# A change to a kernel

A Trainium2 kernel in raw Bass. Each change is traced through the code before it is run; then its result is given, and at the end why.

## The inputs

From the reference program:

~~~python
kernel_name = 'mk_audio_tower_d4_tok_audfeat512_r4_7ce488'
~~~

The reference program's inputs, by name, type and shape:

~~~text
x: float32 [4, 750, 128]
L0_tok_weight: float32 [128, 384]
L0_tok_bias: float32 [128]
L0_attn_expand: float32 [128, 544]
L0_attn_project: float32 [256, 128]
L0_attn_position_bias_mult: float32 []
L0_ffn_gfc1_w: float32 [128, 128]
L0_ffn_gfc1_b: float32 [128]
L0_ffn_gfc2_w: float32 [8, 128]
L0_ffn_gfc2_b: float32 [8]
L0_ffn_W1: float32 [512, 128]
L0_ffn_b1: float32 [512]
L0_ffn_W2: float32 [128, 512]
L0_ffn_b2: float32 [128]
L0_ffn_ln_g: float32 [128]
L0_ffn_ln_b: float32 [128]
L0_ffn_tv_W1: float32 [8, 512, 128]
L0_ffn_tv_b1: float32 [8, 512]
L0_ffn_tv_W2: float32 [8, 128, 512]
L0_ffn_tv_b2: float32 [8, 128]
L0_ffn_tv_ln_g: float32 [8, 128]
L0_ffn_tv_ln_b: float32 [8, 128]
L1_attn_Wq: float32 [128, 128]
L1_attn_bq: float32 [128]
L1_attn_Wk: float32 [128, 128]
L1_attn_bk: float32 [128]
L1_attn_Wv: float32 [128, 128]
L1_attn_bv: float32 [128]
L1_attn_Wo: float32 [128, 128]
L1_attn_bo: float32 [128]
L1_ffn_gate_Wk: float32 [128, 128]
L1_ffn_gate_bk: float32 [128]
L1_ffn_expert_queries: float32 [8, 128]
L1_ffn_Wqkv: float32 [8, 384, 128]
L1_ffn_bqkv: float32 [8, 384]
L1_ffn_Wo: float32 [8, 128, 128]
L1_ffn_bo: float32 [8, 128]
L1_ffn_g1: float32 [8, 128]
L1_ffn_be1: float32 [8, 128]
L1_ffn_W1: float32 [8, 512, 128]
L1_ffn_bf1: float32 [8, 512]
L1_ffn_W2: float32 [8, 128, 512]
L1_ffn_bf2: float32 [8, 128]
L1_ffn_g2: float32 [8, 128]
L1_ffn_be2: float32 [8, 128]
L2_attn_Wq: float32 [128, 128]
L2_attn_Wk: float32 [128, 128]
L2_attn_Wv: float32 [128, 128]
L2_attn_W1: float32 [16, 256]
L2_attn_b1: float32 [16]
L2_attn_W2: float32 [1, 16]
L2_attn_b2: float32 [1]
L2_ffn_attn_w: float32 [128, 1]
L2_ffn_attn_b: float32 [1]
L2_ffn_gate_w: float32 [128, 8]
L2_ffn_gate_b: float32 [8]
L2_ffn_w1: float32 [8, 128, 512]
L2_ffn_b1: float32 [8, 512]
L2_ffn_w2: float32 [8, 512, 128]
L2_ffn_b2: float32 [8, 128]
L3_attn_Wq: float32 [1024, 128]
L3_attn_Wk: float32 [1024, 128]
L3_attn_Wv: float32 [1024, 128]
L3_attn_Wo: float32 [128, 1024]
L3_ffn_gate_w: float32 [128, 8]
L3_ffn_gate_b: float32 [8]
L3_ffn_w1: float32 [8, 128, 256]
L3_ffn_b1: float32 [8, 256]
L3_ffn_w2: float32 [8, 256, 128]
L3_ffn_b2: float32 [8, 128]
~~~

## The kernel

This version passes the check below. Parts that the changes do not touch are left out, as marked.

~~~python
from contextlib import ExitStack, contextmanager
# ... lines 2 to 8 stand in the diff
XY = mybir.AxisListType.XY
B, T_IN, D = 4, 750, 128
CONTEXT = 3
T = T_IN - CONTEXT + 1
P = 128
NT = (T + P - 1) // P
TP = NT * P
H0 = 3 * P
HALVES = ((0, H0), (H0, T))
E = 8
QK0 = 16
HD = D // E
F = 512
FT = F // P
F3 = 256
WINDOW = 128
PAD = WINDOW // 2
TPAD = TP + 2 * PAD
# ... lines 27 to 35 stand in the diff
W4_UP, W4_DOWN, W4_BIAS, W4_END = 0, 256, 512, 514
CONST = [
    ("ident", P), ("ones", P), ("onehot8", 8), ("rank8", 8),
# ... lines 39 to 42 left out
    ("rope_cos", T), ("rope_sin", T), ("v1", P), ("o1", P), ("band", 2 * P),
    ("gate_k", P), ("gate_kb", 1), ("queries", 8),
    ("q2", P), ("k2", P), ("v2", P), ("hq2", P), ("hk2", P), ("b1_2", 1), ("w2_2", 1),
# ... lines 46 to 53 stand in the diff
    for name, width in parts:
        out[name] = (at, width)
        at += width
    return out, at
CONST_AT, CONST_END = offsets(CONST)
ROWS_AT, ROWS_END = offsets(ROWS)
SEMAPHORES = [
    "loop_entered", "consts_loaded", "decay_ready", "setup_done", "x_loaded", "x_free", "h_free", "h_stored", "wts_free", "wts_loaded0", "wts_loaded1",
    "operand_ready",
    "feat_ready", "feat_done",
    "tok_ready", "tok_done_v", "tok_done_a",
    "turned0", "turned1", "copied0", "copied1",
# ... lines 66 to 71 stand in the diff
class Tally:
    def __init__(self, engine, per_turn):
        self.engine, self.per_turn, self.n, self.loops = engine, per_turn, {}, []
    def now(self, name):
        value = self.n.get(name, 0)
        for register, loop in self.loops:
            per = self.per_turn.get((self.engine, loop, name), 0)
            if per:
                value = register * per + value
        return value
    def take(self, name, count=1):
        self.n[name] = self.n.get(name, 0) + count
        return self.now(name)
    @contextmanager
    def loop(self, eng, name, turns, entered):
        before = dict(self.n)
        eng.sem_inc(entered, 1)
        with eng.Fori(0, turns) as i:
            self.loops.append((i, name))
            yield i
            self.loops.pop()
        for key, n in list(self.n.items()):
            per = n - before.get(key, 0)
            self.per_turn[(self.engine, name, key)] = per
            self.n[key] = before.get(key, 0) + turns * per
def key_tiles(n):
    return list(range((n + P - 1) // P))
class Attention:
    def __init__(self, units, keys, scale, mask=None, additive=False):
        self.units, self.keys, self.scale, self.mask, self.additive = units, keys, scale, mask, additive
def causal_keys(tile):
# ... lines 103 to 111 stand in the diff
    with ExitStack() as ctx:
        def sb(name, shape, dt=F32):
            return ctx.enter_context(nc.sbuf_tensor(name, shape, dt))
        S = {name: ctx.enter_context(nc.semaphore(name)) for name in SEMAPHORES}
        ps = ctx.enter_context(nc.psum_tensor("ps", [P, 8, 512], F32))
# ... lines 117 to 119 left out
        wts = sb("wts", [P, 2, W1_END])
        wrow = sb("wrow", [P, 2, 7 * P])
        xT = sb("xT", [P, TP + CONTEXT - 1])
        h = sb("h", [P, NT, D])
        xn = sb("xn", [P, NT, D])
        x1 = sb("x1", [P, NT, D])
        y = sb("y", [P, NT, D])
        att = sb("att", [P, NT, D])
        xnT = sb("xnT", [P, TPAD])
# ... lines 129 to 135 stand in the diff
        probs = sb("probs", [P, 2, TP])
        probsT = sb("probsT", [P, 6, P])
# ... lines 138 to 148 left out
        rtotal = sb("rtotal", [P, 2])
        half_sum = sb("half_sum", [P, 2])
# ... lines 151 to 156 stand in the diff
        lnb = sb("lnb", [P, P])
        pool_w = sb("pool_w", [P, P])
# ... lines 159 to 161 left out
        pick = sb("pick", [P, NT, 8])
        cand = sb("cand", [P, NT, 8])
# ... lines 164 to 169 stand in the diff
        def R(name):
            at, width = ROWS_AT[name]
            return rows[:, at:at + width]
        ident, ones = C("ident"), C("ones")
        xT_ = xnT[:, PAD:PAD + TP]
        onerow = const[0:1, CONST_AT["ones"][0]:CONST_AT["ones"][0] + P]
        def row(ap):
            return ap[0:1]
        def tile_of(ap, t):
            return ap[:, t * P:(t + 1) * P]
        def flat(ap):
            return ap[:, :, :].rearrange("p t d -> p (t d)")
        def wrow_of(k, r):
# ... lines 183 to 188 stand in the diff
            n = spec.keys(u)
            if spec.mask == "band":
                return C("band")
            at = CONST_AT[spec.mask][0] + (NT - 1 - u % NT) * P
# ... lines 193 to 195 left out
        def _(sp):
            n = Tally("sync", per_turn)
# ... lines 198 to 203 stand in the diff
                sp.dma_start(wts[:, k, 0:src.shape[2]], src[at, :, :]).then_inc(S[f"wts_loaded{k}"], 16)
# ... lines 205 to 214 stand in the diff
                            load(src, srow, pair * 2 + k, k)
                sp.wait_ge(S["wts_free"], n.now("wts_free") + 2)
# ... lines 217 to 219 left out
                sp.dma_start(A["out"][b, full:T, :], h[0:T - full, NT - 1, :]).then_inc(S["h_stored"], 16)
                sp.wait_ge(S["h_stored"], n.take("h_stored", 32))
                sp.sem_inc(S["h_free"], 1)
        @block.gpsimd
        def _(pool):
# ... lines 225 to 227 left out
            def power(times):
                for _ in range(times):
                    pool.wait_ge(S["var_ready"], n.take("var_ready"))
# ... lines 231 to 239 stand in the diff
            def turn(src):
                pe.wait_ge(S["operand_ready"], n.take("operand_ready"))
                for half in range(2):
                    for t in range(3):
                        mm = pe.transpose(ps[:, 4 + half, t * P:(t + 1) * P], src[:, 3 * half + t, :], ident)
                    mm.then_inc(S[f"turned{half}"], 1)
                for half in range(2):
                    pe.wait_ge(S[f"copied{half}"], n.take(f"copied{half}"))
            def feat(blocks, rhs):
                base = n.now("feat_done")
                i = 0
                for w in blocks:
                    m = w.shape[1]
                    for lo, hi in HALVES:
                        if i >= 4:
                            pe.wait_ge(S["feat_done"], base + (i - 3))
                        pe.matmul(ps[0:m, i % 4, 0:hi - lo], w, rhs[:, lo:hi], start=True, stop=True)\
                            .then_inc(S["feat_ready"], 1)
                        i += 1
                pe.wait_ge(S["feat_done"], n.take("feat_done", i))
            def tok(tiles, products, done, width=D):
                base = n.now(done)
                for t in range(tiles):
                    if t >= 4:
                        pe.wait_ge(S[done], base + (t - 3))
                    terms = products(t)
                    for i, (lhs, rhs) in enumerate(terms):
                        mm = pe.matmul(ps[:, 4 + t % 4, 0:width], lhs, rhs, start=(i == 0), stop=(i == len(terms) - 1))
                    mm.then_inc(S["tok_ready"], 1)
                pe.wait_ge(S[done], n.take(done, tiles))
            def attention(spec, query, key, value, dv):
                def scores(u):
                    keys = spec.keys(u)
                    width = keys if keys <= 512 else keys // 2
                    parts = range(keys // width)
                    for a in parts:
                        mm = pe.matmul(ps[:, 2 * (u % 2) + a, 0:width], query(u), key(u)[:, a * width:(a + 1) * width],
# ... lines 277 to 286 left out
                    else:
                        mm.then_inc(S["scores_ready"], 1)
                def spread_out(u):
                    pe.wait_ge(S["probs_ready"], n.take("probs_ready"))
                    tiles = key_tiles(spec.keys(u))
                    for half in range(2):
                        for j in tiles[3 * half:3 * half + 3]:
                            mm = pe.transpose(ps[:, 4 + half, (j % 3) * P:(j % 3 + 1) * P],
                                              probs[:, u % 2, j * P:(j + 1) * P], ident)
                        if tiles[3 * half:]:
                            mm.then_inc(S[f"turned{half}"], 1)
                def weigh(u):
                    tiles = key_tiles(spec.keys(u))
                    for j in tiles:
                        if j % 3 == 0:
                            pe.wait_ge(S[f"copied{j // 3}"], n.take(f"copied{j // 3}"))
                        mm = pe.matmul(ps[:, 6 + u % 2, 0:dv], probsT[:, j, :], value(u, j),
                                       start=(j == 0), stop=(j == len(tiles) - 1))
                    mm.then_inc(S["heads_ready"], 1)
                scores(0)
                scores(1)
                for u in range(spec.units):
                    spread_out(u)
# ... lines 310 to 315 stand in the diff
                tw = C("tok_w")
                tok(NT, lambda t: [(onerow, row(R("tok_b")))] +
                    [(xT[:, t * P + i:(t + 1) * P + i], tw[:, i * P:(i + 1) * P]) for i in range(CONTEXT)], "tok_done_v")
# ... lines 319 to 331 left out
                pe.matmul(ps[:, 4, 0:8], spread[:, :], C("gfc2"), start=True, stop=True).then_inc(S["tok_ready"], 1)
# ... lines 333 to 339 left out
                tok(NT + 1, lambda t: [(vrow[:, t * P:(t + 1) * P], row(R("bv1"))), (tile_of(xnT, t), C("v1"))],
                    "tok_done_v")
                pe.wait_ge(S["operand_ready"], n.take("operand_ready"))
                attention(LAYER1, lambda u: tile_of(QT[:, 0, :], u), lambda u: keyT[:, u * P:(u + 2) * P],
                          lambda u, j: V[:, u + j, :], D)
                turn(att)
                tok(NT, lambda t: [(onerow, row(R("bo1"))), (tile_of(attT, t), C("o1"))], "tok_done_v")
# ... lines 347 to 372 stand in the diff
                feat([C("hq2")], QT[:, 0, :])
                feat([C("hk2")], KT[:, 0, :])
# ... lines 375 to 380 left out
                pe.matmul(ps[:, 4, 0:8], spread[:, :], C("gate_w2"), start=True, stop=True).then_inc(S["tok_ready"], 1)
                pe.wait_ge(S["tok_done_v"], n.take("tok_done_v"))
                with n.loop(pe, "l2", E // 2, S["loop_entered"]):
                    for k in range(2):
                        w = wts[:, k, :]
                        pe.wait_ge(S[f"wts_loaded{k}"], n.take(f"wts_loaded{k}", 32))
# ... lines 387 to 391 left out
                with n.loop(pe, "l3", E // 2, S["loop_entered"]):
                    for k in range(2):
                        w = wts[:, k, :]
                        pe.wait_ge(S[f"wts_loaded{k}"], n.take(f"wts_loaded{k}", 16))
                        feat([w[:, W3_Q:W3_Q + P], w[:, W3_K:W3_K + P]], xT_)
                        tok(NT, lambda t: [(tile_of(xT_, t), w[:, W3_V:W3_V + P])], "tok_done_v")
# ... lines 398 to 400 left out
                        tok(NT, lambda t: [(tile_of(attT, t), w[:, W3_O:W3_O + P])], "tok_done_v")
                turn(xn)
                tok(NT, lambda t: [(onerow, row(R("gate_b3"))), (tile_of(xT_, t), C("gate_w3"))], "tok_done_v", 8)
                with n.loop(pe, "l4", E // 2, S["loop_entered"]):
                    for k in range(2):
                        w = wts[:, k, :]
                        pe.wait_ge(S[f"wts_loaded{k}"], n.take(f"wts_loaded{k}", 32))
# ... lines 408 to 412 left out
        def _(act):
            n = Tally("scalar", per_turn)
            def turned(dst):
                act.wait_ge(S["turned1"], n.take("turned1"))
                act.activation(dst[:, H0:T], ps[:, 5, 0:T - H0], ACT.Copy).then_inc(S["copied1"], 1)
            def feat(blocks):
                i = 0
                for func, dst, opts in blocks:
                    for half, (lo, hi) in enumerate(HALVES):
                        act.wait_ge(S["feat_ready"], n.take("feat_ready"))
                        more = {"accum_out": half_sum[:, half:half + 1]} if "sums" in opts else {}
                        act.activation(dst[:, lo:hi], ps[0:dst.shape[0], i % 4, 0:hi - lo], func,
                                       bias=opts.get("bias", 0.0), **more).then_inc(S["feat_done"], 1)
                        i += 1
            def gelu_rows(dst):
                for t in range(NT):
                    act.wait_ge(S["tok_ready"], n.take("tok_ready"))
                    act.activation(dst[:, t, :], ps[:, 4 + t % 4, 0:D], ACT.Gelu).then_inc(S["tok_done_a"], 1)
            def attention(spec):
# ... lines 432 to 438 left out
                def exponentials(u):
                    act.wait_ge(S["max_ready"], n.take("max_ready"))
                    keys = spec.keys(u)
                    src = masked[:, u % 2, 0:keys] if spec.mask else scores_ap(u, keys)
                    dst = probs[:, u % 2, 0:keys] if spec.mask else cut(probs[:, u % 2, 0:keys], keys)
                    act.activation(dst, src, ACT.Exp, bias=neg_top[:, u % 2:u % 2 + 1],
                                   scale=1.0 if spec.mask else spec.scale,
# ... lines 446 to 464 left out
                            tanh_layer(u + 2)
                        exponentials(u + 2)
# ... lines 467 to 473 stand in the diff
                turned(xT_)
                feat([(ACT.Copy, QT[0:QK0, 0, :], {}), (ACT.Copy, KT[0:QK0, 0, :], {}),
                      (ACT.Copy, hid[:, 0, :], {}), (ACT.Gelu, hid[:, 1, :], {})])
                for t in range(NT):
                    act.wait_ge(S["tok_ready"], n.take("tok_ready"))
                    act.activation(y[:, t, :], ps[:, 4 + t % 4, P:2 * P], ACT.Gelu)
                    act.activation(V[:, t, :], ps[:, 4 + t % 4, 0:P], ACT.Copy).then_inc(S["tok_done_a"], 1)
# ... lines 481 to 493 left out
                turned(attT)
                n.take("tok_ready", NT)
                turned(xT_)
# ... lines 497 to 514 stand in the diff
                feat([(ACT.Identity, hid[:, 3, :], {"bias": C("b1_2")})])
                feat([(ACT.Copy, hid[:, 2, :], {})])
                attention(LAYER2)
# ... lines 518 to 546 left out
        def _(v):
            n = Tally("vector", per_turn)
            def over(ap, tiles, width):
                return ap.unsqueeze(1).to_broadcast([P, tiles, width])
            def ready():
                v.drain().then_inc(S["operand_ready"], 1)
            def norm(src, dst):
                for t in range(NT):
                    v.bn_stats(stats[:, t, :], src[:, t, :])
                v.drain()
                for t in range(NT):
                    v.bn_aggr(mv[:, t, :], stats[:, t, :])
                v.drain()
                v.tensor_scalar(var[:, :], mv[:, :, 1], EPS, None, ALU.add).then_inc(S["var_ready"], 1)
                v.wait_ge(S["rstd_ready"], n.take("rstd_ready"))
                for t in range(NT):
                    v.tensor_scalar(dst[:, t, :], src[:, t, :], mv[:, t, 0:1], rstd[:, t:t + 1],
                                    ALU.subtract, ALU.mult)
                v.drain()
            def turned(dst):
                v.wait_ge(S["turned0"], n.take("turned0"))
                v.tensor_copy(dst[:, 0:H0], ps[:, 4, 0:H0]).then_inc(S["copied0"], 1)
            def tok(tiles, use, done=True):
                for t in range(tiles):
                    v.wait_ge(S["tok_ready"], n.take("tok_ready"))
                    use(t, ps[:, 4 + t % 4, :]).then_inc(S["tok_done_v"], 1)
            def keep_values(t, product):
# ... lines 574 to 576 left out
            def attention(spec, dst):
                def peak(u):
# ... lines 579 to 589 left out
                        v.tensor_scalar(top[:, i:i + 1], top[:, i:i + 1], R("b2_2"), None, ALU.add)
                        v.drain()
                        v.tensor_tensor(neg_top[:, i:i + 1], R("b2_2"), top[:, i:i + 1], ALU.subtract)\
                            .then_inc(S["max_ready"], 1)
                    else:
                        v.tensor_scalar(neg_top[:, i:i + 1], top[:, i:i + 1], -1.0 if spec.mask else -spec.scale,
                                        None, ALU.mult).then_inc(S["max_ready"], 1)
                def copy_half(u):
                    tiles = min(3, len(key_tiles(spec.keys(u))))
                    v.wait_ge(S["turned0"], n.take("turned0"))
                    v.tensor_copy(flat(probsT[:, 0:tiles, :]), ps[:, 4, 0:tiles * P]).then_inc(S["copied0"], 1)
                def divide(u):
                    v.reciprocal(rtotal[:, u % 2:u % 2 + 1], total[:, u % 4:u % 4 + 1])
                    v.drain()
                    v.wait_ge(S["heads_ready"], n.take("heads_ready"))
# ... lines 605 to 614 left out
            def gating(tiles, over_all):
# ... lines 616 to 635 left out
                step(v.tensor_tensor(L2, L, wide(M), ALU.subtract).then_inc(S["logits_ready"], 1))
# ... lines 637 to 646 left out
                step(v.tensor_tensor(PK, PK, CD, ALU.add))
                step(v.tensor_tensor(EX, EX, PK, ALU.mult))
                over_sum(gates[:, :, 0:tiles].rearrange("p e t -> p t e"), EX, EX, 1e-9 if over_all else 0.0)
# ... lines 650 to 664 stand in the diff
                    v.drain()
                    if e:
# ... lines 667 to 672 stand in the diff
            v.sem_inc(S["x_free"], 1)
            v.sem_inc(S["wts_free"], 2)
            with n.loop(v, "batch", B, S["loop_entered"]):
# ... lines 676 to 682 left out
                v.wait_ge(S["feat_done"], n.take("feat_done", 8))
                v.tensor_tensor(hid[:, 2, 0:T], hid[:, 0, 0:T], hid[:, 1, 0:T], ALU.mult)
                n.take("tok_ready", NT)
                v.wait_ge(S["tok_done_a"], n.take("tok_done_a", NT))
# ... lines 687 to 698 left out
                v.wait_ge(S["feat_done"], n.take("feat_done", 2))
# ... lines 700 to 703 left out
                v.wait_ge(S["tok_ready"], n.take("tok_ready"))
                v.tensor_tensor(g8[:, :], ps[:, 4, 0:8], R("gfc2_b"), ALU.add)
# ... lines 706 to 725 left out
                v.tensor_tensor(flat(h), flat(h), flat(y), ALU.add)
                v.drain()
                norm(h, xn)
# ... lines 729 to 734 stand in the diff
                    v.drain()
                    v.tensor_tensor(dst, masked[:, 0, 0:T], masked[:, 1, 0:T], ALU.add)
# ... lines 737 to 746 left out
                turned(xT_)
                n.take("feat_done", 2)
                tok(NT, lambda t, product: v.tensor_scalar(lg[:, t, :], product[:, 0:8], float(D) ** -0.5, None,
# ... lines 750 to 786 stand in the diff
                n.take("feat_done", 4)
                tok(NT, keep_values)
                v.wait_ge(S["feat_done"], n.take("feat_done", 4))
# ... lines 790 to 794 left out
                v.tensor_reduce(hqb[:, :], pairs, X, ALU.add).then_inc(S["query_part_ready"], 1)
# ... lines 796 to 802 left out
                v.wait_ge(S["feat_done"], n.take("feat_done", 2))
                v.tensor_reduce(pooled[:, 0:1], hid[:, 0, 0:T], X, ALU.max)
                v.drain()
                v.tensor_scalar(pooled[:, 0:1], pooled[:, 0:1], R("pool_b"), None, ALU.add)
                v.drain()
                v.tensor_tensor(pooled[:, 1:2], R("pool_b"), pooled[:, 0:1], ALU.subtract)\
# ... lines 809 to 819 left out
                tok(1, lambda t, product: v.tensor_tensor(lg[:, 0, :], product[:, 0:8], R("gate_b2"), ALU.add))
                v.drain()
                gating(1, True)
                with n.loop(v, "l2", E // 2, S["loop_entered"]) as pair:
                    for k in range(2):
# ... lines 825 to 827 left out
                        v.wait_ge(S["tok_done_a"], n.take("tok_done_a", NT))
                        v.scalar_tensor_tensor(flat(h), flat((y, x1)[k]), gcol[:, 0:1], flat(h), ALU.mult, ALU.add)
                        v.drain().then_inc(S["wts_free"], 1)
# ... lines 831 to 833 left out
                with n.loop(v, "l3", E // 2, S["loop_entered"]):
                    for k in range(2):
# ... lines 836 to 841 left out
                        v.drain().then_inc(S["wts_free"], 1)
# ... lines 843 to 848 left out
                with n.loop(v, "l4", E // 2, S["loop_entered"]) as pair:
                    for k in range(2):
# ... lines 851 to 854 left out
                        v.drain().then_inc(S["wts_free"], 1)
def _layout(a):
# ... lines 857 to 860 left out
    def columns(b, tiles):
        return b.reshape(tiles, P).T
# ... lines 863 to 874 left out
    const = {
# ... lines 876 to 898 left out
        "hq2": np.tile(a["L2_attn_W1"][:, :D].T, (1, 8)), "hk2": np.tile(a["L2_attn_W1"][:, D:].T, (1, 8)),
        "b1_2": np.tile(a["L2_attn_b1"], 8)[:, None], "w2_2": np.tile(a["L2_attn_W2"][0], 8)[:, None],
        "pool_w": a["L2_ffn_attn_w"], "gate_w2": a["L2_ffn_gate_w"], "gate_w3": a["L3_ffn_gate_w"],
    }
# ... lines 903 to 924 stand in the diff
        "const": np.concatenate([const[name].reshape(P, width) for name, width in CONST], 1),
# ... lines 926 to 931 stand in the diff
                                        columns(a["L2_ffn_b1"][e], FT)], 1) for e in range(E)]),
        "l2_rows": a["L2_ffn_b2"],
        "l3": np.stack([np.concatenate([a[f"L3_attn_W{c}"][e * D:(e + 1) * D].T for c in "qkv"] +
# ... lines 935 to 954 left out
~~~

## The check

Each version is built for the chip and then run in the instruction-level simulator with its race detector on. The run must end, and the outputs must be finite and agree with the reference within bounds. A version can fail by a data race, a semaphore race, a deadlock, NaN or inf, wrong values, a read of memory that it has not written, or a refusal by the build. The simulator fills memory that was never written with NaN and refuses most reads of bytes that still belong to an earlier tile.

## Change 1, to the kernel above

~~~diff
--- before.py
+++ after.py
@@ -2,7 +2,7 @@
 import concourse.bass as bass
 from concourse import mybir
 F32 = mybir.dt.float32
-I32 = mybir.dt.int32
+BF16 = mybir.dt.bfloat16
 ALU = mybir.AluOpType
 ACT = mybir.ActivationFunctionType
 X = mybir.AxisListType.X
@@ -27,9 +27,9 @@
 EPS = 1e-5
 MERGE = 0.03
 FAR = -1.0e30
-W1_Q, W1_K, W1_V, W1_O, W1_UP, W1_DOWN = 0, 256, 512, 640, 768, 1280
-W1_BIAS = 1792
-W1_END = W1_BIAS + 8
+W1_Q, W1_K, W1_V, W1_O, W1_UP, W1_DOWN = 0, 128, 256, 384, 512, 1024
+W1_BIAS = 1536
+W1_END = W1_BIAS + 6
 R_BV, R_BO, R_BF2, R_G1, R_BE1, R_G2, R_BE2 = range(7)
 W2_UP, W2_DOWN, W2_BIAS, W2_END = 0, 512, 1024, 1028
 W3_Q, W3_K, W3_V, W3_O, W3_END = 0, 128, 256, 384, 512
@@ -46,8 +46,8 @@
     ("pool_w", 1), ("gate_w2", 8), ("gate_w3", 8),
 ]
 ROWS = [
-    ("tok_b", P), ("mult", 1), ("gfc2_b", 8), ("b2", P), ("tv_b2", E * P), ("ln_g", P), ("tv_ln_g", E * P),
-    ("ln_b", P), ("tv_ln_b", E * P), ("bv1", P), ("bo1", P), ("b2_2", 1), ("pool_b", 1), ("gate_b2", 8), ("gate_b3", 8),
+    ("tok_b", P), ("mult", 1), ("gfc2_b", 8), ("b2", P), ("tv_b2", E * P), ("ln_g", P),
+    ("ln_b", P), ("bv1", P), ("bo1", P), ("b2_2", 1), ("pool_b", 1), ("gate_b2", 8), ("gate_b3", 8),
 ]
 def offsets(parts):
     at, out = 0, {}
@@ -66,6 +66,11 @@
     "var_ready", "rstd_ready",
     "scores_ready", "max_ready", "probs_ready", "heads_ready",
     "hidden_ready", "hidden_used",
+    "expert_q_ready", "parts_ready", "stacks_loaded",
+    "peak_ready", "peak_done",
+    "shift_split",
+    "ring_ready", "ring_done",
+    "head_done",
     "query_part_ready",
     "logits_ready", "exps_ready",
 ]
@@ -103,9 +108,28 @@
     return min((tile + 1) * P, T)
 LAYER0 = Attention(NT, lambda u: causal_keys(u % NT), 0.25, "rel")
 LAYER1 = Attention(NT, lambda u: 2 * P, float(D) ** -0.5, "band")
-EXPERT = Attention(E * NT, lambda u: T, float(HD) ** -0.5)
 LAYER2 = Attention(NT, lambda u: T, 1.0, additive=True)
 LAYER3 = Attention(NT, lambda u: causal_keys(u % NT), float(D) ** -0.5, "causal")
+Q_PARTS, K_PARTS = (0, 0, 1, 0, 1, 2), (0, 1, 0, 2, 1, 0)
+STACK = len(Q_PARTS) * HD
+SHIFT = 2
+AHEAD = 9
+PT_RING = 4
+def expert_steps():
+    units, lag = E * NT, 2
+    for m in range(AHEAD):
+        yield "peak", m
+        if m == NT:
+            yield "shift", 0
+    for n in range(units + lag):
+        if n < units:
+            yield "scores", n
+        if n + AHEAD < units:
+            yield "peak", n + AHEAD
+        if n % NT == 4 and n // NT + 1 < E:
+            yield "shift", n // NT + 1
+        if n >= lag:
+            yield "weigh", n - lag
 def cut(ap, n):
     return ap if n <= 512 else ap.rearrange("p (a n) -> p a n", a=2)
 def audio_tower(nc, A, per_turn):
@@ -129,7 +153,6 @@
         attT = sb("attT", [P, TP])
         QT = sb("QT", [P, 2, TP])
         KT = sb("KT", [P, 2, TP])
-        keyT = sb("keyT", [P, TPAD])
         V = sb("V", [P, NT + 1, D])
         hid = sb("hid", [P, FT, TP])
         masked = sb("masked", [P, 2, TP])
@@ -151,6 +174,14 @@
         pooled = sb("pooled", [P, 4])
         spread = sb("spread", [P, P])
         g8 = sb("g8", [P, 8])
+        parts = sb("parts", [P, 2, 3, TP], BF16)
+        q_stack = sb("q_stack", [P, E, TP], BF16)
+        k_stack = sb("k_stack", [STACK + SHIFT, E, TP], BF16)
+        identb = sb("identb", [P, P], BF16)
+        V17 = sb("V17", [P, NT, E, HD + 1])
+        peaks = sb("peaks", [P, 2, NT])
+        peaks2 = sb("peaks2", [P, 2, NT, SHIFT], BF16)
+        rsum = sb("rsum", [P, NT])
         add_w = sb("add_w", [P, 2 * P])
         hqb = sb("hqb", [P, TP // 8])
         lng = sb("lng", [P, P])
@@ -164,6 +195,7 @@
         m1 = sb("m1", [P, NT])
         gates = sb("gates", [P, 8, NT])
         gcol = sb("gcol", [P, NT])
+        keyT = q_stack[:, :, :].rearrange("p e t -> p (e t)").bitcast(F32)[:, 0:TPAD]
         def C(name):
             at, width = CONST_AT[name]
             return const[:, at:at + width]
@@ -183,6 +215,10 @@
             return wrow[:, k, r * P:(r + 1) * P]
         def scores_ap(u, n):
             return ps[:, 2 * (u % 2), 0:n] if n <= 512 else ps[:, 2 * (u % 2):2 * (u % 2) + 2, 0:n // 2]
+        def probsT_ring(n):
+            return (probs, masked)[n % PT_RING // 2][:, n % 2, :]
+        def keys_in(j):
+            return min(P, T - j * P)
         def tanh_ring(g):
             return hid[:, g % 4, :] if g % 4 < 2 else masked[:, g % 4 - 2, :]
         def mask_ap(spec, u):
@@ -198,6 +234,8 @@
             sp.dma_start(const[:, :], A["const"]).then_inc(S["consts_loaded"], 16)
             sp.dma_start(rows[:, :], A["rows"].broadcast_to([P, ROWS_END])).then_inc(S["consts_loaded"], 16)
             sp.dma_start(tv[:, :, :], A["tv"]).then_inc(S["consts_loaded"], 16)
+            sp.dma_start(flat(hid)[:, 0:2 * E * P], A["merge_rows"].broadcast_to([P, 2 * E * P]))\
+                .then_inc(S["consts_loaded"], 16)
             sp.sem_inc(S["h_free"], 1)
             def load(src, srow, at, k):
                 sp.wait_ge(S["wts_free"], n.take("wts_free"))
@@ -205,10 +243,25 @@
                 if srow is not None:
                     sp.dma_start(wrow[:, k, 0:srow.shape[1]], srow[at, :].partition_broadcast(P))\
                         .then_inc(S[f"wts_loaded{k}"], 16)
+            def stacks():
+                sp.wait_ge(S["parts_ready"], n.take("parts_ready"))
+                for i, (stack, order) in enumerate(((q_stack, Q_PARTS), (k_stack, K_PARTS))):
+                    for g, part in enumerate(order):
+                        sp.dma_start(stack[g * HD:(g + 1) * HD, :, 0:T],
+                                     parts[:, i, part, 0:T])\
+                            .then_inc(S["stacks_loaded"], 16)
             with n.loop(sp, "batch", B, S["loop_entered"]) as b:
                 sp.wait_ge(S["x_free"], n.take("x_free"))
                 sp.dma_start(xT[:, 0:T_IN], A["xT"][b, :, :]).then_inc(S["x_loaded"], 16)
-                for stage, src, srow in (("l1", A["l1"], A["l1_rows"]), ("l2", A["l2"], A["l2_rows"]),
+                load(A["l1"], A["l1_rows"], 0, 0)
+                load(A["l1"], A["l1_rows"], 1, 1)
+                stacks()
+                with n.loop(sp, "l1", E // 2 - 1, S["loop_entered"]) as pair:
+                    for k in range(2):
+                        stacks()
+                        load(A["l1"], A["l1_rows"], pair * 2 + (k + 2), k)
+                stacks()
+                for stage, src, srow in (("l2", A["l2"], A["l2_rows"]),
                                          ("l3", A["l3"], None), ("l4", A["l4"], A["l4_rows"])):
                     with n.loop(sp, stage, E // 2, S["loop_entered"]) as pair:
                         for k in range(2):
@@ -231,9 +284,9 @@
                     pool.tensor_tensor(rstd[:, :], var[:, :], minus_half[:, :], ALU.pow).then_inc(S["rstd_ready"], 1)
             with n.loop(pool, "batch", B, S["loop_entered"]):
                 power(6)
-                with n.loop(pool, "l1", E // 2, S["loop_entered"]):
+                with n.loop(pool, "l1", E // 2 - 1, S["loop_entered"]):
                     power(4)
-                power(4)
+                power(4 + 4)
         @block.tensor
         def _(pe):
             n = Tally("tensor", per_turn)
@@ -310,6 +363,58 @@
                     if u + 2 < spec.units:
                         scores(u + 2)
                     weigh(u)
+            def expert_attention():
+                ring0, peak0, head0 = n.now("ring_done"), n.now("peak_done"), n.now("head_done")
+                entry = {}
+                pe.wait_ge(S["stacks_loaded"], n.take("stacks_loaded", 2 * len(Q_PARTS) * 16))
+                def bank():
+                    i = len(entry)
+                    if i >= 3:
+                        pe.wait_ge(S["ring_done"], ring0 + (i - 2))
+                    return ps[:, i % 3, :]
+                for what, n_ in expert_steps():
+                    head, j = n_ // NT, n_ % NT
+                    if what == "peak":
+                        if n_ >= 2:
+                            pe.wait_ge(S["peak_done"], peak0 + (n_ - 1))
+                        m = keys_in(j)
+                        for a in range(2):
+                            mm = pe.matmul(ps[0:m, 3 + 2 * (n_ % 2) + a, 0:T // 2],
+                                           q_stack[0:STACK, head, j * P:j * P + m],
+                                           k_stack[0:STACK, head, a * T // 2:(a + 1) * T // 2], start=True, stop=True)
+                        mm.then_inc(S["peak_ready"], 1)
+                    elif what == "shift":
+                        pe.wait_ge(S["shift_split"], n.take("shift_split"))
+                        for half in range(2):
+                            out = bank()
+                            for t in range(3):
+                                mm = pe.matmul(out[STACK:STACK + SHIFT, t * P:(t + 1) * P],
+                                               peaks2[:, n_ % 2, 3 * half + t, :], identb[:, :], start=True, stop=True)
+                            mm.then_inc(S["ring_ready"], 1)
+                            entry[("shift", n_, half)] = len(entry)
+                    elif what == "scores":
+                        if j == 0:
+                            pe.wait_ge(S["ring_done"], ring0 + (entry[("shift", head, 1)] + 1))
+                        m = keys_in(j)
+                        for half, (lo, hi) in enumerate(HALVES):
+                            out = bank()
+                            pe.matmul(out[0:m, 0:hi - lo], k_stack[:, head, j * P:j * P + m], q_stack[0:STACK + SHIFT, head, lo:hi],
+                                      start=True, stop=True).then_inc(S["ring_ready"], 1)
+                            entry[("scores", n_, half)] = len(entry)
+                    else:
+                        pe.wait_ge(S["ring_done"], ring0 + (entry[("scores", n_, 1)] + 1))
+                        if j == 0 and head >= 1:
+                            pe.wait_ge(S["head_done"], head0 + head)
+                        m = keys_in(j)
+                        for t in range(NT):
+                            mm = pe.matmul(ps[:, 7, t * 32:t * 32 + HD + 1], probsT_ring(n_)[0:m, t * P:(t + 1) * P],
+                                           V17[0:m, j, head, :], start=(j == 0 and t == 0), stop=(j == NT - 1),
+                                           skip_group_check=True)
+                        if j == NT - 1:
+                            mm.then_inc(S["heads_ready"], 1)
+                n.take("ring_done", len(entry))
+                n.take("peak_done", E * NT)
+                n.take("head_done", E)
             pe.wait_ge(S["setup_done"], 1)
             with n.loop(pe, "batch", B, S["loop_entered"]):
                 pe.wait_ge(S["x_loaded"], n.take("x_loaded", 16))
@@ -347,26 +452,33 @@
                 turn(xn)
                 feat([C("gate_k")], xT_)
                 tok(NT, lambda t: [(tile_of(hid[:, 0, :], t), C("queries"))], "tok_done_v", 8)
-                with n.loop(pe, "l1", E // 2, S["loop_entered"]):
-                    for k in range(2):
-                        w = wts[:, k, :]
-                        pe.wait_ge(S[f"wts_loaded{k}"], n.take(f"wts_loaded{k}", 32))
-                        feat([w[:, W1_Q + i * P:W1_Q + (i + 1) * P] for i in range(4)], xT_)
-                        tok(NT, lambda t: [(onerow, row(wrow_of(k, R_BV))), (tile_of(xT_, t), w[:, W1_V:W1_V + P])],
-                            "tok_done_v")
-                        def head(ap, u):
-                            q = 32 * ((u // NT) % 4)
-                            return ap[q:q + HD, (u // NT) // 4, :]
-                        attention(EXPERT, lambda u: tile_of(head(QT, u), u % NT), lambda u: head(KT, u),
-                                  lambda u, j: V[:, j, (u // NT) * HD:(u // NT + 1) * HD], HD)
-                        turn(att)
-                        tok(NT, lambda t: [(onerow, row(wrow_of(k, R_BO))), (tile_of(attT, t), w[:, W1_O:W1_O + P])],
-                            "tok_done_v")
-                        turn(x1)
-                        feat([w[:, W1_UP + f * P:W1_UP + (f + 1) * P] for f in range(FT)], attT)
-                        tok(NT, lambda t: [(onerow, row(wrow_of(k, R_BF2)))] +
-                            [(tile_of(hid[:, f, :], t), w[:, W1_DOWN + f * P:W1_DOWN + (f + 1) * P]) for f in range(FT)],
-                            "tok_done_a")
+                def project(k):
+                    w = wts[:, k, :]
+                    pe.wait_ge(S[f"wts_loaded{k}"], n.take(f"wts_loaded{k}", 32))
+                    feat([w[:, W1_Q:W1_Q + P], w[:, W1_K:W1_K + P]], xT_)
+                    tok(NT, lambda t: [(onerow, row(wrow_of(k, R_BV))), (tile_of(xT_, t), w[:, W1_V:W1_V + P])],
+                        "tok_done_v")
+                def finish(k):
+                    w = wts[:, k, :]
+                    turn(att)
+                    tok(NT, lambda t: [(onerow, row(wrow_of(k, R_BO))), (tile_of(attT, t), w[:, W1_O:W1_O + P])],
+                        "tok_done_v")
+                    turn(x1)
+                    feat([w[:, W1_UP + f * P:W1_UP + (f + 1) * P] for f in range(FT)], attT)
+                    tok(NT, lambda t: [(onerow, row(wrow_of(k, R_BF2)))] +
+                        [(tile_of(hid[:, f, :], t), w[:, W1_DOWN + f * P:W1_DOWN + (f + 1) * P]) for f in range(FT)],
+                        "tok_done_a")
+                project(0)
+                with n.loop(pe, "l1", E // 2 - 1, S["loop_entered"]):
+                    for k in range(2):
+                        expert_attention()
+                        project(1 - k)
+                        finish(k)
+                expert_attention()
+                project(1)
+                finish(0)
+                expert_attention()
+                finish(1)
                 turn(xn)
                 feat([C("q2"), C("k2")], xT_)
                 tok(NT, lambda t: [(tile_of(xT_, t), C("v2"))], "tok_done_v")
@@ -467,7 +579,7 @@
             def gate_exponentials(tiles):
                 act.wait_ge(S["logits_ready"], n.take("logits_ready"))
                 act.activation(ex[:, 0:tiles, :], lg2[:, 0:tiles, :], ACT.Exp).then_inc(S["exps_ready"], 1)
-            act.wait_ge(S["consts_loaded"], 48)
+            act.wait_ge(S["consts_loaded"], 64)
             act.activation(C("rel"), C("rel"), ACT.Sigmoid, bias=R("mult")).then_inc(S["decay_ready"], 1)
             with n.loop(act, "batch", B, S["loop_entered"]):
                 n.take("tok_ready", NT)
@@ -497,18 +609,44 @@
                 feat([(ACT.Identity, hid[:, 0, :], {"bias": C("gate_kb")})])
                 n.take("tok_ready", NT)
                 gate_exponentials(NT)
-                with n.loop(act, "l1", E // 2, S["loop_entered"]):
-                    for k in range(2):
-                        bias = wts[:, k, W1_BIAS:W1_BIAS + 8]
-                        feat([(ACT.Identity, (QT, KT)[i // 2][:, i % 2, :], {"bias": bias[:, i:i + 1]})
-                              for i in range(4)])
-                        n.take("tok_ready", NT)
-                        attention(EXPERT)
-                        turned(attT)
-                        n.take("tok_ready", NT)
-                        turned(attT)
-                        feat([(ACT.Gelu, hid[:, f, :], {"bias": bias[:, 4 + f:5 + f]}) for f in range(FT)])
-                        gelu_rows(y)
+                def project(k):
+                    bias = wts[:, k, W1_BIAS:W1_BIAS + 6]
+                    feat([(ACT.Identity, (QT, KT)[i][:, 0, :], {"bias": bias[:, i:i + 1]}) for i in range(2)])
+                    n.take("tok_ready", NT)
+                def finish(k):
+                    bias = wts[:, k, W1_BIAS:W1_BIAS + 6]
+                    turned(attT)
+                    n.take("tok_ready", NT)
+                    turned(attT)
+                    feat([(ACT.Gelu, hid[:, f, :], {"bias": bias[:, 2 + f:3 + f]}) for f in range(FT)])
+                    gelu_rows(y)
+                def expert_attention():
+                    i = 0
+                    for what, n_ in expert_steps():
+                        if what not in ("scores", "shift"):
+                            continue
+                        for lo, hi in HALVES:
+                            act.wait_ge(S["ring_ready"], n.take("ring_ready"))
+                            if what == "shift":
+                                act.activation(q_stack[STACK:STACK + SHIFT, n_, lo:hi],
+                                               ps[STACK:STACK + SHIFT, i % 3, 0:hi - lo], ACT.Copy)\
+                                    .then_inc(S["ring_done"], 1)
+                            else:
+                                m = keys_in(n_ % NT)
+                                act.activation(probsT_ring(n_)[0:m, lo:hi], ps[0:m, i % 3, 0:hi - lo], ACT.Exp,
+                                               scale=float(HD) ** -0.5).then_inc(S["ring_done"], 1)
+                            i += 1
+                project(0)
+                with n.loop(act, "l1", E // 2 - 1, S["loop_entered"]):
+                    for k in range(2):
+                        expert_attention()
+                        project(1 - k)
+                        finish(k)
+                expert_attention()
+                project(1)
+                finish(0)
+                expert_attention()
+                finish(1)
                 turned(xT_)
                 feat([(ACT.Copy, QT[:, 0, :], {}), (ACT.Copy, KT[:, 0, :], {})])
                 n.take("tok_ready", NT)
@@ -650,15 +788,20 @@
             def gate_column(e, tiles):
                 v.tensor_copy(gcol[:, 0:tiles], gates[:, e, 0:tiles])
                 v.drain()
-            for buf in (xT, xnT, attT, keyT, add_w):
+            for buf in (xT, xnT, attT, add_w):
                 v.memset(buf[:, :], 0.0)
-            for buf in (QT, KT, hid, probs, masked):
+            v.memset(peaks[:, :, :], 0.0)
+            v.memset(V17[:, :, :, HD:HD + 1], 1.0)
+            v.memset(k_stack[STACK:STACK + SHIFT, :, :], -1.0)
+            for buf in (QT, KT, probs, masked):
                 v.memset(buf[:, :, :], 0.0)
             v.drain()
-            v.wait_ge(S["consts_loaded"], 48)
+            v.wait_ge(S["consts_loaded"], 64)
+            v.tensor_copy(identb[:, :], ident)
             v.tensor_scalar(add_w[:, P:P + 8], C("onehot8"), C("w2_2"), None, ALU.mult)
             v.tensor_scalar(pool_w[:, :], ones, C("pool_w"), None, ALU.mult)
-            for out, base, tasks in ((lng, R("ln_g"), R("tv_ln_g")), (lnb, R("ln_b"), R("tv_ln_b"))):
+            for out, base, at in ((lng, R("ln_g"), 0), (lnb, R("ln_b"), E * P)):
+                tasks = flat(hid)[:, at:at + E * P]
                 for e in range(E):
                     dst = out[:, :] if e == 0 else spread[:, :]
                     v.tensor_tensor(dst, tasks[:, e * P:(e + 1) * P], base, ALU.subtract)
@@ -667,6 +810,8 @@
                         v.tensor_tensor(out[:, :], out[:, :], spread[:, :], ALU.add)
                         v.drain()
                 v.scalar_tensor_tensor(out[:, :], out[:, :], MERGE, base, ALU.mult, ALU.add)
+            v.drain()
+            v.memset(hid[:, :, :], 0.0)
             v.wait_ge(S["decay_ready"], 1)
             v.tensor_tensor(C("rel"), C("rel"), C("causal"), ALU.add)
             v.drain().then_inc(S["setup_done"], 1)
@@ -729,6 +874,8 @@
                 ready()
                 turned(xT_)
                 v.wait_ge(S["feat_done"], n.take("feat_done", 8))
+                v.memset(keyT[:, 0:PAD], 0.0)
+                v.memset(keyT[:, PAD + T:TPAD], 0.0)
                 for i, dst in ((0, QT[:, 0, 0:T]), (2, keyT[:, PAD:PAD + T])):
                     v.tensor_tensor(masked[:, 0, 0:T], hid[:, i, 0:T], C("rope_cos"), ALU.mult)
                     v.tensor_tensor(masked[:, 1, 0:T], hid[:, i + 1, 0:T], C("rope_sin"), ALU.mult)
@@ -750,37 +897,84 @@
                                                            ALU.mult))
                 v.drain()
                 gating(NT, True)
-                with n.loop(v, "l1", E // 2, S["loop_entered"]) as pair:
-                    for k in range(2):
-                        def rows_over(r):
-                            return over(wrow_of(k, r), NT, D)
-                        n.take("feat_done", 8)
-                        tok(NT, keep_values)
-                        attention(EXPERT, lambda u: att[:, u % NT, (u // NT) * HD:(u // NT + 1) * HD])
-                        ready()
-                        turned(attT)
-                        tok(NT, lambda t, product: v.tensor_tensor(y[:, t, :], product[:, 0:D], xn[:, t, :], ALU.add))
-                        v.drain()
-                        norm(y, x1)
-                        v.tensor_tensor(x1[:, :, :], x1[:, :, :], rows_over(R_G1), ALU.mult)
-                        v.drain()
-                        v.tensor_tensor(x1[:, :, :], x1[:, :, :], rows_over(R_BE1), ALU.add)
-                        ready()
-                        turned(attT)
-                        n.take("feat_done", 8)
-                        n.take("tok_ready", NT)
-                        v.wait_ge(S["tok_done_a"], n.take("tok_done_a", NT))
-                        v.tensor_tensor(flat(y), flat(y), flat(x1), ALU.add)
-                        v.drain()
-                        norm(y, y)
-                        v.tensor_tensor(y[:, :, :], y[:, :, :], rows_over(R_G2), ALU.mult)
-                        gate_column(pair * 2 + k, NT)
-                        v.tensor_tensor(y[:, :, :], y[:, :, :], rows_over(R_BE2), ALU.add)
-                        v.drain()
-                        for t in range(NT):
-                            v.scalar_tensor_tensor(h[:, t, :], y[:, t, :], gcol[:, t:t + 1], h[:, t, :],
-                                                   ALU.mult, ALU.add)
-                        v.drain().then_inc(S["wts_free"], 1)
+                def project():
+                    v.wait_ge(S["feat_done"], n.take("feat_done", 4))
+                    for i, src in ((0, QT), (1, KT)):
+                        v.tensor_copy(parts[:, i, 0, 0:T], src[:, 0, 0:T])
+                    v.drain()
+                    for i, src in ((0, QT), (1, KT)):
+                        v.tensor_tensor(src[:, 1, 0:T], src[:, 0, 0:T], parts[:, i, 0, 0:T], ALU.subtract)
+                    v.drain()
+                    for i, src in ((0, QT), (1, KT)):
+                        v.tensor_copy(parts[:, i, 1, 0:T], src[:, 1, 0:T])
+                    v.drain()
+                    for i, src in ((0, QT), (1, KT)):
+                        v.tensor_tensor(parts[:, i, 2, 0:T], src[:, 1, 0:T], parts[:, i, 1, 0:T], ALU.subtract)
+                    v.drain().then_inc(S["parts_ready"], 1)
+                    tok(NT, lambda t, product: v.tensor_copy(V17[:, t, :, 0:HD], product[:, 0:D].rearrange(
+                        "p (h d) -> p h d", h=E)))
+                def expert_attention():
+                    for what, n_ in expert_steps():
+                        head, j = n_ // NT, n_ % NT
+                        if what == "peak":
+                            m = keys_in(j)
+                            v.wait_ge(S["peak_ready"], n.take("peak_ready"))
+                            v.tensor_reduce(peaks[0:m, head % 2, j:j + 1],
+                                            ps[0:m, 3 + 2 * (n_ % 2):5 + 2 * (n_ % 2), 0:T // 2], XY, ALU.max)\
+                                .then_inc(S["peak_done"], 1)
+                            if j == NT - 1:
+                                v.drain()
+                                v.tensor_copy(peaks2[:, head % 2, :, 0], peaks[:, head % 2, :])
+                                v.drain()
+                                v.tensor_tensor(peaks2[:, head % 2, :, 1], peaks[:, head % 2, :],
+                                                peaks2[:, head % 2, :, 0], ALU.subtract).then_inc(S["shift_split"], 1)
+                        elif what == "weigh" and j == NT - 1:
+                            v.wait_ge(S["heads_ready"], n.take("heads_ready"))
+                            sums = ps[:, 7, 0:32 * NT].rearrange("p (t c) -> p t c", c=32)
+                            v.reciprocal(rsum[:, :], sums[:, :, HD])
+                            v.drain()
+                            v.tensor_tensor(att[:, :, head * HD:(head + 1) * HD], sums[:, :, 0:HD],
+                                            rsum[:, :].unsqueeze(2).to_broadcast([P, NT, HD]), ALU.mult)\
+                                .then_inc(S["head_done"], 1)
+                    v.drain()
+                def finish(e, k):
+                    def rows_over(r):
+                        return over(wrow_of(k, r), NT, D)
+                    ready()
+                    turned(attT)
+                    tok(NT, lambda t, product: v.tensor_tensor(y[:, t, :], product[:, 0:D], xn[:, t, :], ALU.add))
+                    v.drain()
+                    norm(y, x1)
+                    v.tensor_tensor(x1[:, :, :], x1[:, :, :], rows_over(R_G1), ALU.mult)
+                    v.drain()
+                    v.tensor_tensor(x1[:, :, :], x1[:, :, :], rows_over(R_BE1), ALU.add)
+                    ready()
+                    turned(attT)
+                    n.take("feat_done", 8)
+                    n.take("tok_ready", NT)
+                    v.wait_ge(S["tok_done_a"], n.take("tok_done_a", NT))
+                    v.tensor_tensor(flat(y), flat(y), flat(x1), ALU.add)
+                    v.drain()
+                    norm(y, y)
+                    v.tensor_tensor(y[:, :, :], y[:, :, :], rows_over(R_G2), ALU.mult)
+                    gate_column(e, NT)
+                    v.tensor_tensor(y[:, :, :], y[:, :, :], rows_over(R_BE2), ALU.add)
+                    v.drain()
+                    for t in range(NT):
+                        v.scalar_tensor_tensor(h[:, t, :], y[:, t, :], gcol[:, t:t + 1], h[:, t, :],
+                                               ALU.mult, ALU.add)
+                    v.drain().then_inc(S["wts_free"], 1)
+                project()
+                with n.loop(v, "l1", E // 2 - 1, S["loop_entered"]) as pair:
+                    for k in range(2):
+                        expert_attention()
+                        project()
+                        finish(pair * 2 + k, k)
+                expert_attention()
+                project()
+                finish(E - 2, 0)
+                expert_attention()
+                finish(E - 1, 1)
                 norm(h, xn)
                 ready()
                 turned(xT_)
@@ -903,22 +1097,19 @@
     rows = {
         "tok_b": a["L0_tok_bias"], "mult": a["L0_attn_position_bias_mult"].reshape(1), "gfc2_b": a["L0_ffn_gfc2_b"],
         "b2": a["L0_ffn_b2"], "tv_b2": a["L0_ffn_tv_b2"].reshape(-1), "ln_g": a["L0_ffn_ln_g"],
-        "tv_ln_g": a["L0_ffn_tv_ln_g"].reshape(-1), "ln_b": a["L0_ffn_ln_b"],
-        "tv_ln_b": a["L0_ffn_tv_ln_b"].reshape(-1), "bv1": a["L1_attn_bv"], "bo1": a["L1_attn_bo"],
+        "ln_b": a["L0_ffn_ln_b"], "bv1": a["L1_attn_bv"], "bo1": a["L1_attn_bo"],
         "b2_2": a["L2_attn_b2"], "pool_b": a["L2_ffn_attn_b"], "gate_b2": a["L2_ffn_gate_b"],
         "gate_b3": a["L3_ffn_gate_b"],
     }
-    def heads_apart(w):
-        out = np.zeros((E, 32) + w.shape[1:], f32)
-        out[:, :HD] = w.reshape((E, HD) + w.shape[1:])
-        return out.reshape((2, P) + w.shape[1:])
+    def places_first(w):
+        return w.reshape((E, HD) + w.shape[1:]).swapaxes(0, 1).reshape(w.shape)
     l1, l1r = [], []
     for e in range(E):
         wq, wk, wv = a["L1_ffn_Wqkv"][e].reshape(3, D, D)
         bq, bk, bv = a["L1_ffn_bqkv"][e].reshape(3, D)
-        l1.append(np.concatenate([heads_apart(wq).reshape(2 * P, D).T, heads_apart(wk).reshape(2 * P, D).T, wv.T,
+        l1.append(np.concatenate([places_first(wq).T, places_first(wk).T, wv.T,
                                   a["L1_ffn_Wo"][e].T, a["L1_ffn_W1"][e].T, down(a["L1_ffn_W2"][e], FT),
-                                  heads_apart(bq).T, heads_apart(bk).T, columns(a["L1_ffn_bf1"][e], FT)], 1))
+                                  places_first(bq)[:, None], places_first(bk)[:, None], columns(a["L1_ffn_bf1"][e], FT)], 1))
         l1r.append(np.concatenate([bv, a["L1_ffn_bo"][e], a["L1_ffn_bf2"][e], a["L1_ffn_g1"][e], a["L1_ffn_be1"][e],
                                    a["L1_ffn_g2"][e], a["L1_ffn_be2"][e]]))
     out = {
@@ -926,6 +1117,7 @@
         "rows": np.concatenate([rows[name].reshape(width) for name, width in ROWS])[None],
         "tv": np.stack([np.concatenate([a["L0_ffn_tv_W1"][e].T, down(a["L0_ffn_tv_W2"][e], FT)], 1)
                         for e in range(E)], 1),
+        "merge_rows": np.concatenate([a["L0_ffn_tv_ln_g"].reshape(-1), a["L0_ffn_tv_ln_b"].reshape(-1)])[None],
         "xT": a["x"].transpose(0, 2, 1),
         "l1": np.stack(l1), "l1_rows": np.stack(l1r),
         "l2": np.stack([np.concatenate([a["L2_ffn_w1"][e], down(a["L2_ffn_w2"][e].T, FT),
~~~

### Trace

1. Hunks in order.
 - I32 becomes BF16. The W1 offsets shrink to 128-wide Q and K, with 6 bias columns.
 - ROWS drops tv_ln_g and tv_ln_b. Semaphores are added. EXPERT is replaced by `expert_steps` (STACK 96, SHIFT 2, AHEAD 9, PT_RING 4).
 - keyT becomes a view of `q_stack`. New buffers: parts, q_stack, k_stack, identb, V17, peaks, peaks2, rsum.
 - sync: a `merge_rows` load into hid, `stacks()`, and a rearranged l1 order. pool: `power` counts.
 - tensor: `expert_attention` on banks 0-2 (ring), 3-6 (peaks) and 7 (sums), split into project and finish. scalar: the matching order.
 - vector: memsets, merging from hid, keyT padding, bf16 splits, peaks, and division by rsum. Host: `places_first`, `merge_rows`.

2. Layout. `places_first` puts row e*16+d on partition d*8+e. `stacks` copies `parts[:, i, part, 0:T]` (128 x 748) into `stack[g*HD:(g+1)*HD, :, 0:T]` (16 x 8 x 748). Both sides hold the same element count, in order d, e, column. The destination takes its partitions from dim 0 only. Six groups fill rows 0-95. Twelve DMAs of 16 give 192, matching `2 * len(Q_PARTS) * 16`; the full total is awaited, so all have landed. Whether the builder accepts unlike shapes is not settled by the printed lines.

3. Turn counts. sync does 1 + 3*2 + 1 = 8 `stacks`; vector projects 1 + 6 + 1 = 8. Loads are 2 + 6 = 8 experts, the last index being 2*2+3 = 7. Each `finish` holds two norms: 16 in all, and pool gives 3*4 + 4 of its final 8, leaving the earlier 4 for later layers. `consts_loaded` is 64 for four DMAs. These agree.

4. Stack reuse. Could the next `stacks` overwrite q_stack while TensorE reads it? `parts_ready` follows vector's `expert_attention`, which waits for the eighth `heads_ready`, attached to the last weigh matmul. The Trainium skill (TensorE page) states that MATMULs complete in program order, so earlier reads are over. Rows 96-97 of k_stack are set to -1.0 before `setup_done`; rows 96-97 of q_stack are written by the scalar Copy, and scores wait for its `ring_done`. Closed.

5. keyT. The view takes 896 fp32 = 3584 of q_stack's 12288 bytes per partition. Each batch clears 0:64 and 812:896 and the rope writes 64:812, so all 896 columns are rewritten after the experts used the bytes. Closed on content.

6. Ring. Scores n uses slot n%4. Slot reuse needs weigh n-4 finished; step n-1 issues weigh n-3, so weigh n-4 is earlier on TensorE, and scalar waits for scores n's `ring_ready`. Entry i waits for ring_done i-2, hence the bank's former reader. At n=0 and n=47 the same holds. Closed.

7. Peaks. Tile n uses banks 3+2*(n%2) and the next; the wait for n-1 completions covers tile n-2. The last tile has 748-640 = 108 rows; rows 108-127 of peaks stay zero from the memset. `shift_split` follows the sixth reduction of each head. peaks2 alternates by head, and peak 17 is issued after shift 0. Closed.

8. Bank 7 accumulation. Only j=0, t=0 has `start`. It clears the bits of the bank over all four quadrants, so t=1..5 first overwrite in disjoint columns and then add. This is an idiom the Trainium skill allows on its PSUM page. Closed.

9. Padded queries. Weigh reads `probsT_ring(n_)[0:m, t * P:(t + 1) * P]` for t=5: columns 640-767. Who writes 748-767? The exponential writes `probsT_ring(n_)[0:m, lo:hi]`, ending at T=748. What remains is the vector memset of probs and masked to 0.0. The printed earlier writers stop at keys or T: `probs[:, u % 2, 0:keys]` with keys at most 748, and the rope's `masked[:, 0, 0:T]`. Hidden lines could write masked further, but none printed does.

10. Following those zeros for head 0. n=0,1,4,5 use probs and n=2,3 use masked. For t=5, output rows 108-127 receive 0 times V17 in all six products, including the ones column, so `sums[108:128, 5, HD]` is exactly 0. Then `v.reciprocal(rsum[:, :], sums[:, :, HD])` covers all 128 partitions and six tiles: 1/0 is inf in 20 rows of column 5. The next `tensor_tensor` multiplies `sums[:, :, 0:HD]`, which is 0 there, by inf: NaN in `att[108:128, 5, 0:16]`. The denominator has no epsilon. The former code could not do this here: queries stood on PSUM rows, and each padded row had its own exponentials to sum.

11. Does the NaN stay in padding? `turn(att)` transposes all 128 rows of tile 5 against ident. As an ordinary product, NaN*0 contaminates every output column. As a pure transpose, NaN lands in columns 748-767, and scalar copies only 0:364 of bank 5, leaving attT's padding zero. The Trainium skill describes it as a matmul in transpose mode and does not say how NaN passes. Either way, inf and NaN are produced and read on the way, at the first head of the first expert.

12. Leaving expert attention. `n.take("head_done", E)` has no wait. TensorE then runs `project(1 - k)`: it waits for weights loaded earlier and for `feat_done` from scalar, then `tok` writes banks 4, 5, 6, 7 for t=0..3 with a wait only at t>=4. Vector's reading of bank 7 for head 7 (reciprocal, then the multiply) has only its own `head_done` after it. Does anything order tok's t=3 behind it? Scalar's `feat_done` hangs on `feat_ready` alone, and `wts_loaded` on an older `wts_free`. Nothing printed orders them: an unordered write against a read on bank 7. Only the last call is safe, since `finish(1)` begins at `operand_ready`.

13. Other accesses at that boundary. The peak banks are safe through shift 7's wait for `shift_split`, and ring banks through the last `ring_done` wait. V17 is rewritten after the eighth `heads_ready`. rsum's rewrite for head 7 comes after a wait tied to `head_done` 7. Closed.

14. Weighing. There are two faults. The zero denominator arises at head 0 of expert 0 on every schedule, provided no hidden line fills columns 748-767. The bank 7 overlap comes after head 7 and depends on detection of an order that is missing but often met in time. The inf is met first, so the forecast is non-finite values, with the data race as runner-up.

Verdict before the run: it produces NaN or inf (chance of passing: 10 in 100).

### Result

The version produced NaN or inf.

~~~text
NonfiniteError: rsum has 320 nonfinite elements, 2.604166666666667%
~~~

## Trying a fix

Step 10 found this: the message's 2.604166666666667% of `rsum` is 20 of its 128 x 6 elements, the zero sums of rows 108-127. The reciprocal needs a positive floor. Step 12's missing order on bank 7 needs a wait for all `head_done`.

~~~diff
--- before.py
+++ after.py
@@ -415,5 +415,5 @@
                 n.take("ring_done", len(entry))
                 n.take("peak_done", E * NT)
-                n.take("head_done", E)
+                pe.wait_ge(S["head_done"], n.take("head_done", E))
             pe.wait_ge(S["setup_done"], 1)
             with n.loop(pe, "batch", B, S["loop_entered"]):
@@ -932,5 +932,7 @@
                             v.wait_ge(S["heads_ready"], n.take("heads_ready"))
                             sums = ps[:, 7, 0:32 * NT].rearrange("p (t c) -> p t c", c=32)
-                            v.reciprocal(rsum[:, :], sums[:, :, HD])
+                            v.tensor_scalar(rsum[:, :], sums[:, :, HD], 1e-9, None, ALU.add)
+                            v.drain()
+                            v.reciprocal(rsum[:, :], rsum[:, :])
                             v.drain()
                             v.tensor_tensor(att[:, :, head * HD:(head + 1) * HD], sums[:, :, 0:HD],
~~~

Padded rows now give 1e9 times 0, which is 0; real rows hold a sum near 1 or more, which 1e-9 leaves unchanged in fp32. The wait puts the next `tok` after the last read of bank 7, and `head_done` needs only matmuls already issued, so no deadlock follows. The risk left is a later race or an accuracy miss that the inf hid. Chance of passing: 80 in 100.

The patched version passed the check.

The run confirms that the reciprocal is now finite and that nothing else fails the check; the patched version was not run on a chip. The `head_done` wait closes the order found missing in step 12, though no run tested it alone. It stands before `feat` where only the write of bank 7 needs it, so `feat` now waits too, and the last call did not need it. The message's 320 fits the broadcast multiply, which reads each of the 20 values over 16 columns, out of 128 x 6 x 16 elements.

## Why change 1 failed

The rule is arithmetic from the code: a reciprocal over all partitions also divides in padded rows, so its result is finite there only if their sum is not zero. Before the change, query rows stood in the score bank and padded rows had their own exponentials to sum.

Harm on the chip from the division is unclear: NaN would reach padded rows of `att`, but `attT` takes only the real columns. For bank 7, the next TensorE write must wait for VectorE's last read.

The trace in hindsight. Steps 9 and 10 decided it. Step 9 left hidden writers of `masked` open; the count of the message fits columns that still held zero. The NaN in `att` named in steps 10 and 11 was not shown, since the message stops at `rsum`, and how the transpose treats it stays open. Step 12's second fault was not reported by the failing run either; the `head_done` wait in the patched version orders it. Step 13's order for the peak banks holds through `shift_split`, so they need no further wait.

To carry over. When scores are formed with keys on the partitions and the softmax sums come from the weighting matmul, check what the padded query columns hold, and whether their row sum can be exactly zero before a reciprocal over all partitions.
